# Layer 1 computes its activations already transposed: new PSUM layout, ReLU and hi/lo split straight from PSUM, and new PE/ACT/DVE ordering

A Trainium2 kernel in raw Bass, reviewed for correctness before it was run.

## The reference

~~~python
import numpy as np
import jax
import jax.numpy as jnp
def _softmax(x, axis=-1):
    return jax.nn.softmax(x, axis=axis)
def _gelu(x):
    return jax.nn.gelu(x, approximate=True)
def _silu(x):
    return jax.nn.silu(x)
def _sigmoid(x):
    return jax.nn.sigmoid(x)
def _layernorm(x, axis=-1, eps=1e-05):
    m = jnp.mean(x, axis=axis, keepdims=True)
    v = jnp.var(x, axis=axis, keepdims=True)
    return (x - m) / jnp.sqrt(v + eps)
def _scatter_add(tgt, idx, src, axis=0):
    return tgt.at[idx].add(src)
def _segment_sum(src, seg, n):
    return jax.ops.segment_sum(src, seg, n)
kernel_name = 'mk_dlrm_tower_d1_rec_r8_d074cc'
def setup_inputs(seed: int=0):
    np.random.seed(seed)
    _w = jnp.asarray
    def _rec_inputs():
        import jax
        import jax.numpy as jnp
        _tk = jax.random.key(seed)
        ids = jnp.stack([jax.random.randint(jax.random.fold_in(_tk, 200 + f), (512,), 0, v, jnp.int32) for f, v in enumerate([125000, 12500, 1250, 1000, 1000, 1000, 12500, 1000, 1000, 1250, 1000, 12500, 1250, 1250, 12500, 12500, 1250, 1250, 12500, 12500, 1000, 1250, 12500, 1250, 1000, 1000])], axis=1)
        tbl_0 = 0.05 * jax.random.normal(jax.random.fold_in(_tk, 500 + 0), (125000, 128), jnp.float32)
        tbl_1 = 0.05 * jax.random.normal(jax.random.fold_in(_tk, 500 + 1), (12500, 128), jnp.float32)
        tbl_2 = 0.05 * jax.random.normal(jax.random.fold_in(_tk, 500 + 2), (1250, 128), jnp.float32)
        tbl_3 = 0.05 * jax.random.normal(jax.random.fold_in(_tk, 500 + 3), (1000, 128), jnp.float32)
        tbl_4 = 0.05 * jax.random.normal(jax.random.fold_in(_tk, 500 + 4), (1000, 128), jnp.float32)
        tbl_5 = 0.05 * jax.random.normal(jax.random.fold_in(_tk, 500 + 5), (1000, 128), jnp.float32)
        tbl_6 = 0.05 * jax.random.normal(jax.random.fold_in(_tk, 500 + 6), (12500, 128), jnp.float32)
        tbl_7 = 0.05 * jax.random.normal(jax.random.fold_in(_tk, 500 + 7), (1000, 128), jnp.float32)
        tbl_8 = 0.05 * jax.random.normal(jax.random.fold_in(_tk, 500 + 8), (1000, 128), jnp.float32)
        tbl_9 = 0.05 * jax.random.normal(jax.random.fold_in(_tk, 500 + 9), (1250, 128), jnp.float32)
        tbl_10 = 0.05 * jax.random.normal(jax.random.fold_in(_tk, 500 + 10), (1000, 128), jnp.float32)
        tbl_11 = 0.05 * jax.random.normal(jax.random.fold_in(_tk, 500 + 11), (12500, 128), jnp.float32)
        tbl_12 = 0.05 * jax.random.normal(jax.random.fold_in(_tk, 500 + 12), (1250, 128), jnp.float32)
        tbl_13 = 0.05 * jax.random.normal(jax.random.fold_in(_tk, 500 + 13), (1250, 128), jnp.float32)
        tbl_14 = 0.05 * jax.random.normal(jax.random.fold_in(_tk, 500 + 14), (12500, 128), jnp.float32)
        tbl_15 = 0.05 * jax.random.normal(jax.random.fold_in(_tk, 500 + 15), (12500, 128), jnp.float32)
        tbl_16 = 0.05 * jax.random.normal(jax.random.fold_in(_tk, 500 + 16), (1250, 128), jnp.float32)
        tbl_17 = 0.05 * jax.random.normal(jax.random.fold_in(_tk, 500 + 17), (1250, 128), jnp.float32)
        tbl_18 = 0.05 * jax.random.normal(jax.random.fold_in(_tk, 500 + 18), (12500, 128), jnp.float32)
        tbl_19 = 0.05 * jax.random.normal(jax.random.fold_in(_tk, 500 + 19), (12500, 128), jnp.float32)
        tbl_20 = 0.05 * jax.random.normal(jax.random.fold_in(_tk, 500 + 20), (1000, 128), jnp.float32)
        tbl_21 = 0.05 * jax.random.normal(jax.random.fold_in(_tk, 500 + 21), (1250, 128), jnp.float32)
        tbl_22 = 0.05 * jax.random.normal(jax.random.fold_in(_tk, 500 + 22), (12500, 128), jnp.float32)
        tbl_23 = 0.05 * jax.random.normal(jax.random.fold_in(_tk, 500 + 23), (1250, 128), jnp.float32)
        tbl_24 = 0.05 * jax.random.normal(jax.random.fold_in(_tk, 500 + 24), (1000, 128), jnp.float32)
        tbl_25 = 0.05 * jax.random.normal(jax.random.fold_in(_tk, 500 + 25), (1000, 128), jnp.float32)
        _rk = jax.random.fold_in(_tk, 7)
        r_bottom_output = -0.000520686 + 1.00062 * jax.random.normal(jax.random.fold_in(_rk, 101), (512, 128), jnp.float32)
        W_top1 = 0.0456912 * jax.random.normal(jax.random.fold_in(_tk, 801), (479, 512), jnp.float32)
        W_top2 = 0.0441942 * jax.random.normal(jax.random.fold_in(_tk, 802), (512, 256), jnp.float32)
        W_top3 = 0.0625 * jax.random.normal(jax.random.fold_in(_tk, 803), (256, 1), jnp.float32)
        b_top1 = jnp.zeros((512,), jnp.float32)
        b_top2 = jnp.zeros((256,), jnp.float32)
        return (r_bottom_output, ids, tbl_0, tbl_1, tbl_2, tbl_3, tbl_4, tbl_5, tbl_6, tbl_7, tbl_8, tbl_9, tbl_10, tbl_11, tbl_12, tbl_13, tbl_14, tbl_15, tbl_16, tbl_17, tbl_18, tbl_19, tbl_20, tbl_21, tbl_22, tbl_23, tbl_24, tbl_25, W_top1, b_top1, W_top2, b_top2, W_top3)
    r_bottom_output, ids, tbl_0, tbl_1, tbl_2, tbl_3, tbl_4, tbl_5, tbl_6, tbl_7, tbl_8, tbl_9, tbl_10, tbl_11, tbl_12, tbl_13, tbl_14, tbl_15, tbl_16, tbl_17, tbl_18, tbl_19, tbl_20, tbl_21, tbl_22, tbl_23, tbl_24, tbl_25, W_top1, b_top1, W_top2, b_top2, W_top3 = _rec_inputs()
    def _L0_rec_setup():
        import jax, jax.numpy as jnp
        import numpy as np
        NUM_FEATURES = 27
        _TRIU_I, _TRIU_J = np.triu_indices(NUM_FEATURES, k=1)
        key = jax.random.key(seed)
        k1, k2 = jax.random.split(key)
        bottom_output = jax.random.normal(k1, (2048, 128), dtype=jnp.float32)
        embeddings = jax.random.normal(k2, (2048, 26, 128), dtype=jnp.float32)
        return {'bottom_output': bottom_output, 'embeddings': embeddings}
    _L0_rec_all = _L0_rec_setup()
    _L0_rec_in = {k: v for k, v in _L0_rec_all.items() if k in ()}
    del _L0_rec_all
    return {'r_bottom_output': r_bottom_output, 'ids': ids, 'tbl_0': tbl_0, 'tbl_1': tbl_1, 'tbl_2': tbl_2, 'tbl_3': tbl_3, 'tbl_4': tbl_4, 'tbl_5': tbl_5, 'tbl_6': tbl_6, 'tbl_7': tbl_7, 'tbl_8': tbl_8, 'tbl_9': tbl_9, 'tbl_10': tbl_10, 'tbl_11': tbl_11, 'tbl_12': tbl_12, 'tbl_13': tbl_13, 'tbl_14': tbl_14, 'tbl_15': tbl_15, 'tbl_16': tbl_16, 'tbl_17': tbl_17, 'tbl_18': tbl_18, 'tbl_19': tbl_19, 'tbl_20': tbl_20, 'tbl_21': tbl_21, 'tbl_22': tbl_22, 'tbl_23': tbl_23, 'tbl_24': tbl_24, 'tbl_25': tbl_25, 'W_top1': W_top1, 'b_top1': b_top1, 'W_top2': W_top2, 'b_top2': b_top2, 'W_top3': W_top3}
def reference(r_bottom_output, ids, tbl_0, tbl_1, tbl_2, tbl_3, tbl_4, tbl_5, tbl_6, tbl_7, tbl_8, tbl_9, tbl_10, tbl_11, tbl_12, tbl_13, tbl_14, tbl_15, tbl_16, tbl_17, tbl_18, tbl_19, tbl_20, tbl_21, tbl_22, tbl_23, tbl_24, tbl_25, W_top1, b_top1, W_top2, b_top2, W_top3):
    import jax
    import jax.numpy as jnp
    def _L0_rec_ref(bottom_output, embeddings):
        import jax, jax.numpy as jnp
        import numpy as np
        NUM_FEATURES = 27
        _TRIU_I, _TRIU_J = np.triu_indices(NUM_FEATURES, k=1)
        all_emb = jnp.concatenate([bottom_output[:, None, :], embeddings], axis=1)
        gram = jnp.einsum('bfd,bgd->bfg', all_emb, all_emb)
        return gram[:, _TRIU_I, _TRIU_J]
    e = jnp.stack([tbl_0[ids[:, 0]], tbl_1[ids[:, 1]], tbl_2[ids[:, 2]], tbl_3[ids[:, 3]], tbl_4[ids[:, 4]], tbl_5[ids[:, 5]], tbl_6[ids[:, 6]], tbl_7[ids[:, 7]], tbl_8[ids[:, 8]], tbl_9[ids[:, 9]], tbl_10[ids[:, 10]], tbl_11[ids[:, 11]], tbl_12[ids[:, 12]], tbl_13[ids[:, 13]], tbl_14[ids[:, 14]], tbl_15[ids[:, 15]], tbl_16[ids[:, 16]], tbl_17[ids[:, 17]], tbl_18[ids[:, 18]], tbl_19[ids[:, 19]], tbl_20[ids[:, 20]], tbl_21[ids[:, 21]], tbl_22[ids[:, 22]], tbl_23[ids[:, 23]], tbl_24[ids[:, 24]], tbl_25[ids[:, 25]]], axis=1)
    z = _L0_rec_ref(r_bottom_output, e)
    z = z.reshape(z.shape[0], -1)
    h = jnp.concatenate([z, r_bottom_output], axis=1)
    h = jnp.maximum(h @ W_top1 + b_top1, 0.0)
    h = jnp.maximum(h @ W_top2 + b_top2, 0.0)
    y = h @ W_top3
    return y
_drawn_inputs = setup_inputs
def setup_inputs(seed=0):
    import zlib
    import numpy as np
    out = dict(_drawn_inputs(seed))
    spreads = {'b_top1': (0.0, 0.1), 'b_top2': (0.0, 0.1)}
    factors = {}
    for name, (base, spread) in spreads.items():
        noise = np.random.default_rng([zlib.crc32(name.encode()), seed]).standard_normal(out[name].shape)
        drawn = base * np.exp(spread * noise) if base else spread * noise
        out[name] = jnp.asarray(drawn.astype(out[name].dtype))
    for name, factor in factors.items():
        out[name] = (out[name] * factor).astype(out[name].dtype)
    return out
~~~

## The kernel before

This version passed the check below.

~~~python
import concourse.bass as bass
from concourse import mybir
from contextlib import ExitStack
B = 512
D = 128
TABLES = 26
FEATURES = TABLES + 1
TILES = B // 128
LAST = TILES - 1
GROUPS = 32
BANK_GROUPS = GROUPS // 2
ROWS = COLS = FEATURES - 1
KTILES = 4
FIRST = FEATURES - 4 * KTILES
MOVES = [
    (range(7, 11), 0, 10, 0, 14),
    (range(3, 7), 0, 6, 0, 24),
    (range(1, 3), 0, 2, 0, 30)]
BIAS_QUADRANT, BIAS_ROW = 3, 31
N1, N2 = 512, 256
K2 = N1 // 128
LOOKED_UP = [3, 4, 5, 7, 8, 10, 20, 24, 25]
LOOKED = len(LOOKED_UP)
VOCAB = 1000
VP = 125
VP_MAIN = VP // 16 * 16
VK = VOCAB // VP
FIRST_CHUNKS = 2
RING = 3
HOT_RING = 14
CHUNKS = KTILES + 1 + 2
CHUNK_RING = 2 * RING
SLOT_TABLE = [None] + LOOKED_UP + [f for f in range(TABLES) if f not in LOOKED_UP]
def parts_through(t):
    return t + 1 + sum(halved <= t for halved in (LAST - 1, LAST))
def dve_tiles(i):
    return VK - 1 - i % 2
def act_tiles_before(i):
    return i * VK - sum(dve_tiles(j) for j in range(i))
BANKS = [range(g, min(g + 4, FEATURES)) for g in range(LOOKED + 1, FEATURES, 4)]
def tower(nc, bottom, ids, hot_ids, tables, w1, w2, b2, w3, out):
    fp32, fp32r, i32 = mybir.dt.float32, mybir.dt.float32r, mybir.dt.int32
    ALU, ACT = mybir.AluOpType, mybir.ActivationFunctionType
    ctx = ExitStack()
    with ctx:
        def sb(name, shape, dt=fp32):
            return ctx.enter_context(nc.sbuf_tensor(name, shape, dt))
        def pb(name, shape):
            return ctx.enter_context(nc.psum_tensor(name, shape, fp32))
        def sem(name):
            return ctx.enter_context(nc.semaphore(name))
        idx = sb("idx", [128, TILES * TABLES], i32)
        hot = sb("hot", [128, RING, B], i32)
        row0 = sb("row0", [VP, 1], i32)
        row0f = sb("row0f", [VP, 1])
        minus_k = sb("minus_k", [VP, 2])
        tab = sb("tab", [128, RING, VK, D])
        tab_hi = sb("tab_hi", [VP, 2, VK, D], fp32r)
        tab_lo = sb("tab_lo", [VP, 2, VK, D], fp32r)
        square = sb("square", [VP, B])
        onehot = sb("onehot", [VP, HOT_RING, B], fp32r)
        bot = sb("bot", [128, TILES, D])
        emb = sb("emb", [128, 2, TABLES - LOOKED, D])
        embT = sb("embT", [128, TILES, 128, FEATURES])
        bot_hi = sb("bot_hi", [128, TILES, 128], fp32r)
        bot_lo = sb("bot_lo", [128, TILES, 128], fp32r)
        prod = sb("prod", [128, KTILES, 128])
        stage = sb("stage", [FIRST - 1, FIRST - 1, 128])
        prod_hi = sb("prod_hi", [128, KTILES, 128], fp32r)
        prod_lo = sb("prod_lo", [128, KTILES, 128], fp32r)
        w_hi = sb("w_hi", [128, CHUNKS, N1], fp32r)
        w_lo = sb("w_lo", [128, CHUNKS, N1], fp32r)
        b2s = sb("b2s", [1, N2])
        w3s = sb("w3s", [128, N2])
        b2_hi = sb("b2_hi", [1, N2], fp32r)
        b2_lo = sb("b2_lo", [1, N2], fp32r)
        ones = sb("ones", [128, 128])
        ones_r = sb("ones_r", [1, 128], fp32r)
        ident = sb("ident", [128, 128])
        h1 = sb("h1", [128, N1])
        h1T_hi = sb("h1T_hi", [128, K2, 128], fp32r)
        h1T_lo = sb("h1T_lo", [128, K2, 128], fp32r)
        h2w = sb("h2w", [128, N2])
        y = sb("y", [128, TILES])
        pT = [pb(f"pT{i}", [128, 512]) for i in range(2)]
        pG = [pb(f"pG{i}", [128, 2, 512]) for i in range(2)]
        pH1 = pb("pH1", [128, N1])
        pH2 = pb("pH2", [128, N2])
        s_ids = sem("s_ids")
        s_hotids = [sem(f"s_hotids{i}") for i in range(LOOKED)]
        s_tab = [sem(f"s_tab{i}") for i in range(LOOKED)]
        s_tab0_rest = sem("s_tab0_rest")
        s_bot = sem("s_bot")
        s_w = [sem(f"s_w{c}") for c in range(CHUNKS)]
        s_small = sem("s_small")
        s_b2 = sem("s_b2")
        s_ident0 = sem("s_ident0")
        s_ident = sem("s_ident")
        s_row0 = sem("s_row0")
        s_row0f = sem("s_row0f")
        s_rel = sem("s_rel")
        s_ones = sem("s_ones")
        s_prod1 = sem("s_prod1")
        s_row = [[sem(f"s_row{t}_{k}") for k in range(len(BANKS))] for t in range(TILES)]
        s_tabhi = sem("s_tabhi")
        s_tablo = sem("s_tablo")
        s_hotv = sem("s_hotv")
        s_sq = sem("s_sq")
        s_hota = sem("s_hota")
        s_look = sem("s_look")
        s_lookc = sem("s_lookc")
        s_bank = sem("s_bank")
        s_bankv = sem("s_bankv")
        s_banka = sem("s_banka")
        s_bothi = sem("s_bothi")
        s_botlo = sem("s_botlo")
        s_whi = sem("s_whi")
        s_wlo = sem("s_wlo")
        s_gram = sem("s_gram")
        s_gv = sem("s_gv")
        s_ga = sem("s_ga")
        s_stv = sem("s_stv")
        s_sta = sem("s_sta")
        s_moved = sem("s_moved")
        s_movedp = sem("s_movedp")
        s_phi = sem("s_phi")
        s_plo = sem("s_plo")
        s_l1 = sem("s_l1")
        s_h1 = sem("s_h1")
        s_h1p = sem("s_h1p")
        s_h1hi = sem("s_h1hi")
        s_h1lo = sem("s_h1lo")
        s_l2 = sem("s_l2")
        s_y = sem("s_y")
        s_out = sem("s_out")
        block = ctx.enter_context(nc.Block())
        w1_hi, w1_lo = w_hi[:, 0:KTILES + 1, :], w_lo[:, 0:KTILES + 1, :]
        w2_hi, w2_lo = (w[:, KTILES + 1:, :].rearrange("p c (k n) -> p (c k) n", n=N2) for w in (w_hi, w_lo))
        def bank_slots(t, i):
            slots = BANKS[i]
            return embT[:, t, :, slots[0]:slots[-1] + 1]
        def bank(t, i):
            return pT[(t * len(BANKS) + i) % 2][:, 0:128 * len(BANKS[i])].rearrange(
                "d (f p) -> d f p", p=128)
        def hot_rows(i, k):
            return onehot[:, (i * VK + k) % HOT_RING, :]
        def wait_hot_free(engine, i, k):
            if i * VK + k >= HOT_RING:
                engine.wait_ge(s_look, i * VK + k - HOT_RING + 1)
        def chunk(c):
            table = (LOOKED + (c % CHUNK_RING) // 2) % RING
            return tab[:, table, VK // 2 * (c % 2):VK // 2 * (c % 2 + 1), :].rearrange("p k d -> p (k d)")
        def even(t, i):
            return (t * len(BANKS) + i) % 2 == 0
        def gram_blocks(t):
            return pG[t % 2][:, :, 0:BANK_GROUPS * COLS].rearrange("p b (i c) -> p b i c", c=COLS)
        def h1_turned(t, half):
            return pG[t % 2][:, half, 0:256].rearrange("p (k b) -> p k b", b=128)
        def first_columns(copy, t, halves, quadrants):
            for s in quadrants:
                last = copy(stage[:, :, 64 * halves[0] + s:64 * (halves[-1] + 1):4].rearrange(
                                "p k (b i) -> p b i k", i=BANK_GROUPS),
                            gram_blocks(t)[32 * s:32 * s + FIRST - 1, halves[0]:halves[-1] + 1, :, 0:FIRST - 1])
            return last
        def last_columns(copy, t, halves, quadrants):
            for s in quadrants:
                for j in range(4):
                    first = FIRST + 4 * j
                    rows = first + 3
                    last = copy(prod[32 * j:32 * j + rows, :, 64 * halves[0] + s:64 * (halves[-1] + 1):4].rearrange(
                                    "p k (b i) -> p b i k", i=BANK_GROUPS),
                                gram_blocks(t)[32 * s:32 * s + rows, halves[0]:halves[-1] + 1, :, first - 1:first + 3])
            return last
        def h1_parts(t):
            if t < LAST:
                return [(pH1[:, :], slice(0, N1))]
            return [(pH1[:, 0:N1 // 2], slice(0, N1 // 2)), (pT[1][:, 0:N1 // 2], slice(N1 // 2, N1))]
        def move(engine, moved, columns, f0, f1, j, row):
            engine.dma_start(prod[32 * j + row:32 * j + row + f1 - f0, 0:len(columns), :],
                             stage[f0:f1, columns[0] - 1:columns[-1], :]).then_inc(moved, 16)
        @block.sync
        def _(sp):
            def load_table(i, p0, p1, k0, k1, loaded):
                sp.dma_start(tab[p0:p1, i % RING, k0:k1, :], tables[LOOKED_UP[i]].rearrange(
                    "(p k) d -> p k d", k=VK)[p0:p1, k0:k1, :]).then_inc(loaded, 16)
            def load_lookup(i):
                if i >= RING:
                    sp.wait_ge(s_look, (i - RING + 1) * VK)
                sp.dma_start(hot[:, i % RING, :], hot_ids[i:i + 1, :].broadcast_to([128, B])).then_inc(s_hotids[i], 16)
                load_table(i, 0, VP_MAIN, 0, VK, s_tab[i])
                load_table(i, VP_MAIN, VP, 0, VK, s_tab[i])
            def load_weights(c):
                if c < CHUNK_RING:
                    sp.wait_ge(s_look, (LOOKED - RING + c // 2 + 1) * VK)
                else:
                    sp.wait_ge(s_wlo, c - CHUNK_RING + 1)
                if c <= KTILES:
                    dst, src = chunk(c), w1[:, c, :]
                else:
                    dst = chunk(c).rearrange("p (k n) -> p k n", n=N2)
                    src = w2.rearrange("(k p) n -> p k n", p=128)[:, 2 * (c - KTILES - 1):2 * (c - KTILES), :]
                sp.dma_start(dst, src).then_inc(s_w[c], 16)
            sp.dma_start(idx[:, :], ids.rearrange("(p t) f -> p (t f)", t=TILES)).then_inc(s_ids, 16)
            load_table(0, 0, VP_MAIN, 0, VK // 2, s_tab[0])
            load_table(0, VP_MAIN, VP, 0, VK, s_tab[0])
            load_table(0, 0, VP_MAIN, VK // 2, VK, s_tab0_rest)
            sp.dma_start(bot[:, :, :], bottom.rearrange("(p t) d -> p t d", t=TILES)).then_inc(s_bot, 16)
            load_lookup(1)
            load_lookup(2)
            sp.dma_start(b2s[:, :], b2.unsqueeze(0)).then_inc(s_small, 16)
            sp.dma_start(w3s[:, :], w3.rearrange("n o -> o n").broadcast_to([128, N2])).then_inc(s_small, 16)
            for i in range(RING, LOOKED):
                load_lookup(i)
            for c in range(CHUNKS):
                load_weights(c)
            for t in range(TILES):
                sp.wait_ge(s_stv, parts_through(t))
                sp.wait_ge(s_sta, parts_through(t))
                if t > 0:
                    sp.wait_ge(s_phi, t)
                    sp.wait_ge(s_plo, t)
                for step in MOVES if t < LAST else MOVES[1:]:
                    move(sp, s_moved, *step)
            sp.wait_ge(s_y, TILES)
            sp.dma_start(out.rearrange("(p t) o -> p (t o)", t=TILES), y[:, :]).then_inc(s_out, 16)
            sp.wait_ge(s_out, 16)
        @block.gpsimd
        def _(pool):
            nc.gpsimd.iota(row0[:, :], [[0, 1]], base=0, channel_multiplier=VK).then_inc(s_row0, 1)
            nc.gpsimd.memset(ident[:, :], 0.0).then_inc(s_ident0, 1)
            pool.wait_ge(s_ident0, 1)
            nc.gpsimd.affine_select(out=ident[:, :], in_=ident[:, :], compare_op=ALU.not_equal, fill=1.0,
                                    base=0, pattern=[[-1, 128]], channel_multiplier=1).then_inc(s_ident, 1)
            pool.wait_ge(s_ids, 16)
            for t in range(TILES):
                for i, slots in enumerate(BANKS):
                    if t >= 2:
                        pool.wait_ge(s_bank, 1 + (t - 2) * len(BANKS) + i + 1)
                    for g in slots:
                        f = SLOT_TABLE[g]
                        c = t * TABLES + f
                        nc.gpsimd.indirect_dma_start(
                            out=emb[:, t % 2, g - LOOKED - 1, :], out_offset=None, in_=tables[f],
                            in_offset=bass.IndirectOffsetOnAxis(ap=idx[:, c:c + 1], axis=0),
                        ).then_inc(s_row[t][i], 16)
            pool.wait_ge(s_stv, parts_through(LAST))
            pool.wait_ge(s_sta, parts_through(LAST))
            pool.wait_ge(s_phi, LAST)
            pool.wait_ge(s_plo, LAST)
            move(nc.gpsimd, s_movedp, *MOVES[0])
        @block.vector
        def _(dve):
            def copy_bank(t, i):
                if even(t, i):
                    dve.wait_ge(s_bank, 1 + t * len(BANKS) + i + 1)
                    nc.vector.tensor_copy(bank_slots(t, i), bank(t, i).rearrange("d f p -> d p f")).then_inc(s_bankv, 1)
            def subtract(lo, whole, hi):
                return nc.vector.tensor_tensor(lo, whole, hi, ALU.subtract)
            def low_products(t):
                if t > 0:
                    dve.wait_ge(s_l1, t)
                dve.wait_ge(s_gv, parts_through(t))
                dve.wait_ge(s_phi, t + 1)
                subtract(prod_lo[:, :, :], prod[:, :, :], prod_hi[:, :, :]).then_inc(s_plo, 1)
            def copy_stage(t, halves=(0, 1)):
                dve.wait_ge(s_gram, 2 * t + halves[-1] + 1)
                if t > 0:
                    dve.wait_ge(s_moved, 16 * len(MOVES) * t)
                first_columns(nc.vector.tensor_copy, t, halves, (0, 1)).then_inc(s_stv, 1)
            def copy_products(t, halves=(0, 1)):
                if t == 0:
                    dve.wait_ge(s_prod1, 1)
                else:
                    dve.wait_ge(s_phi, t)
                    dve.wait_ge(s_plo, t)
                last_columns(nc.vector.tensor_copy, t, halves, (0, 1)).then_inc(s_gv, 1)
            def low_weights(c0, c1):
                for c in range(c0, c1):
                    dve.wait_ge(s_whi, c + 1)
                    subtract(w_lo[:, c, :], chunk(c), w_hi[:, c, :]).then_inc(s_wlo, 1)
            def low_h1(t):
                for half in range(2):
                    dve.wait_ge(s_h1hi, 2 * t + half + 1)
                    if t > 0:
                        dve.wait_ge(s_l2, t)
                    subtract(h1T_lo[:, 2 * half:2 * half + 2, :], h1_turned(t, half),
                             h1T_hi[:, 2 * half:2 * half + 2, :]).then_inc(s_h1lo, 1)
            def layer3(t):
                dve.wait_ge(s_l2, t + 1)
                if t > 0:
                    dve.wait_ge(s_y, t)
                nc.vector.scalar_tensor_tensor(out=h2w[:, :], in0=pH2[:, :], scalar=0.0, in1=w3s[:, :],
                                               op0=ALU.max, op1=ALU.mult, accum_out=y[:, t:t + 1]).then_inc(s_y, 1)
            for m in range(2):
                nc.vector.memset(minus_k[:, m:m + 1], -float(VK - 2 + m))
            nc.vector.memset(ones[:, :], 1.0).then_inc(s_ones, 1)
            dve.wait_ge(s_row0, 1)
            nc.vector.tensor_copy(row0f[:, :], row0[:, :]).then_inc(s_row0f, 1)
            dve.wait_ge(s_row0f, 1)
            for i in range(LOOKED):
                dve.wait_ge(s_hotids[i], 16)
                nc.vector.tensor_scalar(hot[0:VP, i % RING, :], hot[0:VP, i % RING, :], row0f[:, :], None,
                                        ALU.subtract).then_inc(s_rel, 1)
                dve.wait_ge(s_rel, i + 1)
                for k in range(dve_tiles(i)):
                    wait_hot_free(dve, i, k)
                    nc.vector.tensor_scalar(hot_rows(i, k), hot[0:VP, i % RING, :], float(k), None,
                                            ALU.is_equal).then_inc(s_hotv, 1)
                dve.wait_ge(s_tabhi, i + 2)
                if i >= 2:
                    dve.wait_ge(s_look, (i - 1) * VK)
                subtract(tab_lo[:, i % 2, :, :], tab[0:VP, i % RING, :, :], tab_hi[:, i % 2, :, :]).then_inc(s_tablo, 1)
                if 2 <= i < 2 + len(BANKS):
                    copy_bank(0, i - 2)
            low_weights(0, FIRST_CHUNKS)
            for i in range(LOOKED - 2, len(BANKS)):
                copy_bank(0, i)
            dve.wait_ge(s_bothi, 1)
            subtract(bot_lo[:, :, :], embT[:, :, :, 0], bot_hi[:, :, :]).then_inc(s_botlo, 1)
            dve.wait_ge(s_small, 32)
            nc.vector.tensor_copy(ones_r[:, :], ones[0:1, :]).then_inc(s_b2, 1)
            nc.vector.tensor_copy(b2_hi[:, :], b2s[:, :]).then_inc(s_b2, 1)
            dve.wait_ge(s_b2, 2)
            subtract(b2_lo[:, :], b2s[:, :], b2_hi[:, :]).then_inc(s_b2, 1)
            copy_bank(1, 0)
            copy_bank(1, 1)
            low_weights(2, 3)
            copy_bank(1, 2)
            copy_bank(1, 3)
            low_weights(3, 4)
            copy_bank(1, 4)
            low_weights(4, KTILES + 1)
            copy_stage(0)
            copy_bank(2, 0)
            copy_bank(2, 1)
            copy_products(0)
            low_products(0)
            copy_stage(1)
            low_weights(KTILES + 1, CHUNKS)
            copy_products(1)
            copy_bank(2, 2)
            low_h1(0)
            copy_bank(2, 3)
            copy_bank(2, 4)
            low_products(1)
            layer3(0)
            copy_stage(2, [0])
            copy_products(2, [0])
            copy_stage(2, [1])
            copy_products(2, [1])
            copy_bank(3, 0)
            copy_bank(3, 1)
            low_h1(1)
            low_products(2)
            copy_bank(3, 2)
            layer3(1)
            copy_bank(3, 3)
            copy_bank(3, 4)
            copy_stage(3, [0])
            copy_products(3, [0])
            low_h1(2)
            copy_stage(3, [1])
            copy_products(3, [1])
            layer3(2)
            low_products(3)
            low_h1(3)
            layer3(3)
        @block.scalar
        def _(act):
            def copy_bank(t, i):
                if not even(t, i):
                    act.wait_ge(s_bank, 1 + t * len(BANKS) + i + 1)
                    nc.scalar.copy(bank_slots(t, i), bank(t, i).rearrange("d f p -> d p f")).then_inc(s_banka, 1)
            def start_lookup(i):
                if i >= 2:
                    act.wait_ge(s_look, (i - 1) * VK)
                step = VK // 2 if i == 0 else VK
                for k in range(0, VK, step):
                    if k == 0:
                        act.wait_ge(s_tab[i], 32)
                    else:
                        act.wait_ge(s_tab0_rest, 16)
                    nc.scalar.copy(tab_hi[:, i % 2, k:k + step, :], tab[0:VP, i % RING, k:k + step, :]).then_inc(s_tabhi, 1)
                act.wait_ge(s_rel, i + 1)
                for k in range(dve_tiles(i), VK):
                    n = act_tiles_before(i) + k - dve_tiles(i)
                    if n > 0:
                        act.wait_ge(s_hota, n)
                    nc.scalar.activation(square[:, :], hot[0:VP, i % RING, :], ACT.Square,
                                         bias=minus_k[:, k - VK + 2:k - VK + 3]).then_inc(s_sq, 1)
                    act.wait_ge(s_sq, n + 1)
                    wait_hot_free(act, i, k)
                    nc.scalar.activation(hot_rows(i, k), square[:, :], ACT.Relu,
                                         bias=ones[0:VP, 0:1], scale=-1.0).then_inc(s_hota, 1)
            def high_weights(c0, c1):
                for c in range(c0, c1):
                    act.wait_ge(s_w[c], 16)
                    nc.scalar.copy(w_hi[:, c, :], chunk(c)).then_inc(s_whi, 1)
            def high_products(t):
                if t > 0:
                    act.wait_ge(s_l1, t)
                act.wait_ge(s_gv, parts_through(t))
                act.wait_ge(s_ga, parts_through(t))
                act.wait_ge(s_moved, 16 * (len(MOVES) * (t + 1) - (t == LAST)))
                if t == LAST:
                    act.wait_ge(s_movedp, 16)
                nc.scalar.copy(prod_hi[:, :, :], prod[:, :, :]).then_inc(s_phi, 1)
            def copy_stage(t, halves=(0, 1)):
                act.wait_ge(s_gram, 2 * t + halves[-1] + 1)
                if t > 0:
                    act.wait_ge(s_moved, 16 * len(MOVES) * t)
                first_columns(nc.scalar.copy, t, halves, (2, 3)).then_inc(s_sta, 1)
            def copy_products(t, halves=(0, 1)):
                if t == 0:
                    act.wait_ge(s_prod1, 1)
                else:
                    act.wait_ge(s_phi, t)
                    act.wait_ge(s_plo, t)
                last_columns(nc.scalar.copy, t, halves, (2, 3)).then_inc(s_ga, 1)
            def relu(t, halves=(0, 1)):
                for half in halves:
                    act.wait_ge(s_l1, t + 1 if t < LAST else t + 1 + half)
                    if t > 0:
                        act.wait_ge(s_h1p, 2 * (t - 1) + half + 1)
                    cols = slice(N1 // 2 * half, N1 // 2 * (half + 1))
                    psum = pH1[:, cols] if t < LAST else h1_parts(t)[half][0]
                    nc.scalar.activation(h1[:, cols], psum, ACT.Relu).then_inc(s_h1, 1)
            def high_h1(t, halves=(0, 1)):
                for half in halves:
                    act.wait_ge(s_h1p, 2 * t + half + 1)
                    if t > 0:
                        act.wait_ge(s_l2, t)
                    nc.scalar.copy(h1T_hi[:, 2 * half:2 * half + 2, :], h1_turned(t, half)).then_inc(s_h1hi, 1)
            act.wait_ge(s_ones, 1)
            nc.scalar.copy(prod[:, :, :], ones[:, :].unsqueeze(1).broadcast_to([128, KTILES, 128])).then_inc(s_prod1, 1)
            act.wait_ge(s_prod1, 1)
            act.dma_start(hot[:, 0, :], hot_ids[0:1, :].broadcast_to([128, B])).then_inc(s_hotids[0], 16)
            start_lookup(0)
            for i in range(LOOKED):
                if i + 1 < LOOKED:
                    start_lookup(i + 1)
                else:
                    high_weights(0, FIRST_CHUNKS)
                if i == 0:
                    act.wait_ge(s_bank, 1)
                    nc.scalar.copy(embT[:, :, :, 0], pT[1][:, :].rearrange("d (t p) -> d t p", p=128)).then_inc(s_banka, 1)
                act.wait_ge(s_look, (i + 1) * VK)
                nc.scalar.copy(embT[:, :, :, 1 + i], pG[i % 2][:, 0, :].rearrange(
                    "d (t p) -> d t p", p=128)).then_inc(s_lookc, 1)
                if 0 < i <= len(BANKS):
                    copy_bank(0, i - 1)
            act.wait_ge(s_banka, 1)
            nc.scalar.copy(bot_hi[:, :, :], embT[:, :, :, 0]).then_inc(s_bothi, 1)
            copy_bank(1, 0)
            copy_bank(1, 1)
            high_weights(2, 3)
            copy_bank(1, 2)
            copy_bank(1, 3)
            high_weights(3, 4)
            copy_bank(1, 4)
            high_weights(4, KTILES + 1)
            copy_stage(0)
            copy_bank(2, 0)
            copy_bank(2, 1)
            copy_products(0)
            high_products(0)
            copy_stage(1)
            high_weights(KTILES + 1, CHUNKS)
            copy_products(1)
            relu(0)
            copy_bank(2, 2)
            high_h1(0)
            copy_bank(2, 3)
            high_products(1)
            copy_bank(2, 4)
            copy_stage(2, [0])
            copy_products(2, [0])
            copy_stage(2, [1])
            copy_products(2, [1])
            relu(1)
            copy_bank(3, 0)
            copy_bank(3, 1)
            high_h1(1)
            high_products(2)
            copy_bank(3, 2)
            copy_bank(3, 3)
            copy_bank(3, 4)
            relu(2)
            copy_stage(3, [0])
            copy_products(3, [0])
            high_h1(2)
            copy_stage(3, [1])
            copy_products(3, [1])
            high_products(3)
            for half in range(2):
                relu(3, [half])
                high_h1(3, [half])
        @block.tensor
        def _(pe):
            def transpose_bank(t, i):
                slots = BANKS[i]
                pe.wait_ge(s_row[t][i], 16 * len(slots))
                n = (t * len(BANKS) + i) // 2
                if not even(t, i):
                    pe.wait_ge(s_banka, 1 + n)
                elif n > 0:
                    pe.wait_ge(s_bankv, n)
                for m, g in enumerate(slots):
                    last = nc.tensor.transpose(bank(t, i)[:, m, :], emb[:, t % 2, g - LOOKED - 1, :], ident[:, :])
                last.then_inc(s_bank, 1)
            def gram(t, half):
                if half == 0:
                    copied = (t + 1) * len(BANKS)
                    pe.wait_ge(s_bankv, (copied + 1) // 2)
                    pe.wait_ge(s_banka, 1 + copied // 2)
                for i in range(BANK_GROUPS):
                    for s in range(4):
                        p = 4 * (half * BANK_GROUPS + i) + s
                        last = nc.tensor.matmul(gram_blocks(t)[32 * s:32 * s + ROWS, half, i, :],
                                                embT[:, t, p, 0:ROWS], embT[:, t, p, 1:FEATURES], start=True, stop=True)
                last.then_inc(s_gram, 1)
            def high_terms(psum, a_hi, b_hi, b_lo, start, ready):
                for k in range(b_hi.shape[1]):
                    ready(k)
                    nc.tensor.matmul(psum, a_hi[:, k, :], b_hi[:, k, :], start=start and k == 0, stop=False)
                    nc.tensor.matmul(psum, a_hi[:, k, :], b_lo[:, k, :], start=False, stop=False)
            def low_terms(psum, a_lo, b_hi, stop, ready):
                K = b_hi.shape[1]
                for k in range(K):
                    ready(k)
                    last = nc.tensor.matmul(psum, a_lo[:, k, :], b_hi[:, k, :], start=False, stop=stop and k == K - 1)
                return last
            def layer1_bottom(t):
                if t == 0:
                    pe.wait_ge(s_wlo, KTILES + 1)
                    pe.wait_ge(s_bothi, 1)
                    pe.wait_ge(s_botlo, 1)
                else:
                    pe.wait_ge(s_h1, 2 * t)
                for psum, cols in h1_parts(t):
                    high_terms(psum, bot_hi[:, t:t + 1, :], w1_hi[:, KTILES:, cols], w1_lo[:, KTILES:, cols], True,
                               lambda k: None)
                    low_terms(psum, bot_lo[:, t:t + 1, :], w1_hi[:, KTILES:, cols], False, lambda k: None)
            def layer1_high(t, part, ks=range(KTILES)):
                psum, cols = part
                k0, k1 = ks[0], ks[-1] + 1
                high_terms(psum, prod_hi[:, k0:k1, :], w1_hi[:, k0:k1, cols], w1_lo[:, k0:k1, cols], False,
                           lambda k: pe.wait_ge(s_phi, t + 1))
            def layer1_low(t, part):
                psum, cols = part
                low_terms(psum, prod_lo, w1_hi[:, 0:KTILES, cols], True,
                          lambda k: pe.wait_ge(s_plo, t + 1)).then_inc(s_l1, 1)
            def layer1_products(t):
                for part in h1_parts(t):
                    layer1_high(t, part)
                    layer1_low(t, part)
            def transpose_h1(t, halves=(0, 1)):
                for half in halves:
                    pe.wait_ge(s_h1, 2 * t + half + 1)
                    for n in range(2):
                        col = 128 * (2 * half + n)
                        last = nc.tensor.transpose(h1_turned(t, half)[:, n, :], h1[:, col:col + 128], ident[:, :])
                    last.then_inc(s_h1p, 1)
            def layer2_high(t, half):
                if half == 0:
                    if t == 0:
                        pe.wait_ge(s_wlo, CHUNKS)
                        pe.wait_ge(s_b2, 3)
                    else:
                        pe.wait_ge(s_y, t)
                    nc.tensor.matmul(pH2[:, :], ones_r[:, :], b2_hi[:, :], start=True, stop=False)
                    nc.tensor.matmul(pH2[:, :], ones_r[:, :], b2_lo[:, :], start=False, stop=False)
                tiles = slice(2 * half, 2 * half + 2)
                high_terms(pH2[:, :], h1T_hi[:, tiles, :], w2_hi[:, tiles, :], w2_lo[:, tiles, :], False,
                           lambda k: pe.wait_ge(s_h1hi, 2 * t + half + 1))
            def layer2_low(t, half):
                tiles = slice(2 * half, 2 * half + 2)
                last = low_terms(pH2[:, :], h1T_lo[:, tiles, :], w2_hi[:, tiles, :], half == 1,
                                 lambda k: pe.wait_ge(s_h1lo, 2 * t + half + 1))
                if half == 1:
                    last.then_inc(s_l2, 1)
            def layer2(t):
                for half in range(2):
                    layer2_high(t, half)
                for half in range(2):
                    layer2_low(t, half)
            for i in range(LOOKED):
                if i >= 2:
                    pe.wait_ge(s_lookc, i - 1)
                for k in range(VK):
                    pe.wait_ge(s_tabhi, i + 1 if i == 0 and k < VK // 2 else i + 2)
                    if k < dve_tiles(i):
                        pe.wait_ge(s_hotv, i * VK - act_tiles_before(i) + k + 1)
                    else:
                        pe.wait_ge(s_hota, act_tiles_before(i) + k - dve_tiles(i) + 1)
                    nc.tensor.matmul(pG[i % 2][:, 0, :], tab_hi[:, i % 2, k, :], hot_rows(i, k),
                                     start=(k == 0), stop=False)
                pe.wait_ge(s_tablo, i + 1)
                for k in range(VK):
                    nc.tensor.matmul(pG[i % 2][:, 0, :], tab_lo[:, i % 2, k, :], hot_rows(i, k),
                                     start=False, stop=(k == VK - 1)).then_inc(s_look, 1)
                if i == 0:
                    pe.wait_ge(s_ident, 1)
                    pe.wait_ge(s_bot, 16)
                    for t in range(TILES):
                        last = nc.tensor.transpose(pT[1][:, 128 * t:128 * (t + 1)], bot[:, t, :], ident[:, :])
                    last.then_inc(s_bank, 1)
                elif i <= len(BANKS):
                    transpose_bank(0, i - 1)
            transpose_bank(1, 0)
            transpose_bank(1, 1)
            pe.wait_ge(s_lookc, LOOKED)
            gram(0, 0)
            transpose_bank(1, 2)
            transpose_bank(1, 3)
            transpose_bank(1, 4)
            gram(0, 1)
            transpose_bank(2, 0)
            transpose_bank(2, 1)
            gram(1, 0)
            layer1_bottom(0)
            gram(1, 1)
            layer1_products(0)
            transpose_bank(2, 2)
            transpose_h1(0)
            transpose_bank(2, 3)
            layer2(0)
            transpose_bank(2, 4)
            gram(2, 0)
            layer1_bottom(1)
            gram(2, 1)
            layer1_products(1)
            transpose_bank(3, 0)
            transpose_bank(3, 1)
            transpose_h1(1)
            layer2(1)
            transpose_bank(3, 2)
            layer1_bottom(2)
            whole, = h1_parts(2)
            layer1_high(2, whole, range(0, 2))
            transpose_bank(3, 3)
            layer1_high(2, whole, range(2, 3))
            transpose_bank(3, 4)
            layer1_high(2, whole, range(3, 4))
            layer1_low(2, whole)
            gram(3, 0)
            transpose_h1(2)
            gram(3, 1)
            layer2(2)
            layer1_bottom(3)
            first, second = h1_parts(3)
            layer1_high(3, first)
            layer1_low(3, first)
            layer1_high(3, second)
            transpose_h1(3, [0])
            layer1_low(3, second)
            layer2_high(3, 0)
            transpose_h1(3, [1])
            layer2_low(3, 0)
            layer2_high(3, 1)
            layer2_low(3, 1)
def weight_rows():
    import numpy as np
    zero = FEATURES * (FEATURES - 1) // 2 + D + 1
    feature = [0] + [f + 1 for f in SLOT_TABLE[1:]]
    rows = np.full((4, 32, KTILES + 1), zero)
    place = {(f, g): ((g - FIRST) // 4, f, (g - FIRST) % 4) for g in range(FIRST, FEATURES) for f in range(g)}
    for columns, f0, f1, j, row in MOVES:
        place.update({(f, g): (j, row + f - f0, k) for k, g in enumerate(columns) for f in range(f0, min(f1, g))})
    for (f, g), at in place.items():
        a, b = sorted((feature[f], feature[g]))
        rows[at] = a * (2 * FEATURES - a - 1) // 2 + b - a - 1
    rows[BIAS_QUADRANT, BIAS_ROW, 0] = zero - 1
    rows = rows.reshape(128, KTILES + 1)
    rows[:, KTILES] = zero - 1 - D + np.arange(D)
    return rows
def kernel(**inputs):
    import numpy as np
    import concourse.bacc as bacc
    from concourse import mybir
    from concourse.bass_utils import run_bass_kernel_spmd as run
    nc = bacc.Bacc("TRN2", target_bir_lowering=False, num_devices=1)
    w1 = np.asarray(inputs["W_top1"])
    b1 = np.asarray(inputs["b_top1"])
    ids = np.asarray(inputs["ids"])
    arrays = {"bottom": inputs["r_bottom_output"], "ids": ids}
    arrays["hot_ids"] = ids.reshape(128, TILES, TABLES).transpose(2, 1, 0)[LOOKED_UP].reshape(LOOKED, B)
    arrays.update({f"tbl_{f}": inputs[f"tbl_{f}"] for f in range(TABLES)})
    arrays["w1"] = np.concatenate([w1, b1[None], np.zeros_like(b1[None])])[weight_rows()]
    arrays.update({"w2": inputs["W_top2"], "b2": inputs["b_top2"], "w3": inputs["W_top3"]})
    arrays = {name: np.ascontiguousarray(a) for name, a in arrays.items()}
    aps = {name: nc.dram_tensor(name, a.shape, mybir.dt.from_np(a.dtype), kind="ExternalInput").ap()
           for name, a in arrays.items()}
    out = nc.dram_tensor("out", (B, 1), mybir.dt.float32, kind="ExternalOutput").ap()
    tower(nc, aps["bottom"], aps["ids"], aps["hot_ids"], [aps[f"tbl_{f}"] for f in range(TABLES)],
          aps["w1"], aps["w2"], aps["b2"], aps["w3"], out)
    r = run(nc, [arrays], core_ids=[0])
    return r.results[0]["out"]
~~~

## The change

Layer 1 now uses the weights as the stationary operand and the products as the moving operand, so PSUM directly holds h1 transposed, in four 128-row chunks. This removes the h1 buffer in SBUF, the PE transposes and the separate ReLU pass. ScalarE applies ReLU while it rounds the high part out of PSUM, and VectorE forms the low part as max(x, 0) minus that high part in one instruction. The last tile keeps its two halves in two banks, so its evacuation overlaps the remaining matmuls.

~~~diff
--- before.py
+++ after.py
@@ -76,9 +76,8 @@
         b2_lo = sb("b2_lo", [1, N2], fp32r)
         ones = sb("ones", [128, 128])
         ones_r = sb("ones_r", [1, 128], fp32r)
         ident = sb("ident", [128, 128])
-        h1 = sb("h1", [128, N1])
         h1T_hi = sb("h1T_hi", [128, K2, 128], fp32r)
         h1T_lo = sb("h1T_lo", [128, K2, 128], fp32r)
         h2w = sb("h2w", [128, N2])
         y = sb("y", [128, TILES])
@@ -125,10 +124,8 @@
         s_movedp = sem("s_movedp")
         s_phi = sem("s_phi")
         s_plo = sem("s_plo")
         s_l1 = sem("s_l1")
-        s_h1 = sem("s_h1")
-        s_h1p = sem("s_h1p")
         s_h1hi = sem("s_h1hi")
         s_h1lo = sem("s_h1lo")
         s_l2 = sem("s_l2")
         s_y = sem("s_y")
@@ -153,10 +150,8 @@
         def even(t, i):
             return (t * len(BANKS) + i) % 2 == 0
         def gram_blocks(t):
             return pG[t % 2][:, :, 0:BANK_GROUPS * COLS].rearrange("p b (i c) -> p b i c", c=COLS)
-        def h1_turned(t, half):
-            return pG[t % 2][:, half, 0:256].rearrange("p (k b) -> p k b", b=128)
         def first_columns(copy, t, halves, quadrants):
             for s in quadrants:
                 last = copy(stage[:, :, 64 * halves[0] + s:64 * (halves[-1] + 1):4].rearrange(
                                 "p k (b i) -> p b i k", i=BANK_GROUPS),
@@ -170,12 +165,12 @@
                     last = copy(prod[32 * j:32 * j + rows, :, 64 * halves[0] + s:64 * (halves[-1] + 1):4].rearrange(
                                     "p k (b i) -> p b i k", i=BANK_GROUPS),
                                 gram_blocks(t)[32 * s:32 * s + rows, halves[0]:halves[-1] + 1, :, first - 1:first + 3])
             return last
-        def h1_parts(t):
-            if t < LAST:
-                return [(pH1[:, :], slice(0, N1))]
-            return [(pH1[:, 0:N1 // 2], slice(0, N1 // 2)), (pT[1][:, 0:N1 // 2], slice(N1 // 2, N1))]
+        def h1_half(t, half):
+            bank = pT[1] if t == LAST and half == 1 else pH1
+            first = 0 if t == LAST else N1 // 2 * half
+            return bank[:, first:first + N1 // 2].rearrange("p (c b) -> p c b", b=128)
         def move(engine, moved, columns, f0, f1, j, row):
             engine.dma_start(prod[32 * j + row:32 * j + row + f1 - f0, 0:len(columns), :],
                              stage[f0:f1, columns[0] - 1:columns[-1], :]).then_inc(moved, 16)
         @block.sync
@@ -257,9 +252,9 @@
             def subtract(lo, whole, hi):
                 return nc.vector.tensor_tensor(lo, whole, hi, ALU.subtract)
             def low_products(t):
                 if t > 0:
-                    dve.wait_ge(s_l1, t)
+                    dve.wait_ge(s_l1, 2 * t)
                 dve.wait_ge(s_gv, parts_through(t))
                 dve.wait_ge(s_phi, t + 1)
                 subtract(prod_lo[:, :, :], prod[:, :, :], prod_hi[:, :, :]).then_inc(s_plo, 1)
             def copy_stage(t, halves=(0, 1)):
@@ -282,10 +277,11 @@
                 for half in range(2):
                     dve.wait_ge(s_h1hi, 2 * t + half + 1)
                     if t > 0:
                         dve.wait_ge(s_l2, t)
-                    subtract(h1T_lo[:, 2 * half:2 * half + 2, :], h1_turned(t, half),
-                             h1T_hi[:, 2 * half:2 * half + 2, :]).then_inc(s_h1lo, 1)
+                    nc.vector.scalar_tensor_tensor(out=h1T_lo[:, 2 * half:2 * half + 2, :], in0=h1_half(t, half), scalar=0.0,
+                                                   in1=h1T_hi[:, 2 * half:2 * half + 2, :], op0=ALU.max,
+                                                   op1=ALU.subtract).then_inc(s_h1lo, 1)
             def layer3(t):
                 dve.wait_ge(s_l2, t + 1)
                 if t > 0:
                     dve.wait_ge(s_y, t)
@@ -397,9 +393,9 @@
                     act.wait_ge(s_w[c], 16)
                     nc.scalar.copy(w_hi[:, c, :], chunk(c)).then_inc(s_whi, 1)
             def high_products(t):
                 if t > 0:
-                    act.wait_ge(s_l1, t)
+                    act.wait_ge(s_l1, 2 * t)
                 act.wait_ge(s_gv, parts_through(t))
                 act.wait_ge(s_ga, parts_through(t))
                 act.wait_ge(s_moved, 16 * (len(MOVES) * (t + 1) - (t == LAST)))
                 if t == LAST:
@@ -416,22 +412,15 @@
                 else:
                     act.wait_ge(s_phi, t)
                     act.wait_ge(s_plo, t)
                 last_columns(nc.scalar.copy, t, halves, (2, 3)).then_inc(s_ga, 1)
-            def relu(t, halves=(0, 1)):
-                for half in halves:
-                    act.wait_ge(s_l1, t + 1 if t < LAST else t + 1 + half)
-                    if t > 0:
-                        act.wait_ge(s_h1p, 2 * (t - 1) + half + 1)
-                    cols = slice(N1 // 2 * half, N1 // 2 * (half + 1))
-                    psum = pH1[:, cols] if t < LAST else h1_parts(t)[half][0]
-                    nc.scalar.activation(h1[:, cols], psum, ACT.Relu).then_inc(s_h1, 1)
-            def high_h1(t, halves=(0, 1)):
-                for half in halves:
-                    act.wait_ge(s_h1p, 2 * t + half + 1)
+            def high_h1(t):
+                for half in range(2):
+                    act.wait_ge(s_l1, 2 * t + 2 if t < LAST else 2 * t + half + 1)
                     if t > 0:
                         act.wait_ge(s_l2, t)
-                    nc.scalar.copy(h1T_hi[:, 2 * half:2 * half + 2, :], h1_turned(t, half)).then_inc(s_h1hi, 1)
+                    nc.scalar.activation(h1T_hi[:, 2 * half:2 * half + 2, :], h1_half(t, half),
+                                         ACT.Relu).then_inc(s_h1hi, 1)
             act.wait_ge(s_ones, 1)
             nc.scalar.copy(prod[:, :, :], ones[:, :].unsqueeze(1).broadcast_to([128, KTILES, 128])).then_inc(s_prod1, 1)
             act.wait_ge(s_prod1, 1)
             act.dma_start(hot[:, 0, :], hot_ids[0:1, :].broadcast_to([128, B])).then_inc(s_hotids[0], 16)
@@ -466,9 +455,8 @@
             high_products(0)
             copy_stage(1)
             high_weights(KTILES + 1, CHUNKS)
             copy_products(1)
-            relu(0)
             copy_bank(2, 2)
             high_h1(0)
             copy_bank(2, 3)
             high_products(1)
@@ -476,26 +464,22 @@
             copy_stage(2, [0])
             copy_products(2, [0])
             copy_stage(2, [1])
             copy_products(2, [1])
-            relu(1)
             copy_bank(3, 0)
             copy_bank(3, 1)
             high_h1(1)
             high_products(2)
             copy_bank(3, 2)
             copy_bank(3, 3)
             copy_bank(3, 4)
-            relu(2)
             copy_stage(3, [0])
             copy_products(3, [0])
             high_h1(2)
             copy_stage(3, [1])
             copy_products(3, [1])
             high_products(3)
-            for half in range(2):
-                relu(3, [half])
-                high_h1(3, [half])
+            high_h1(3)
         @block.tensor
         def _(pe):
             def transpose_bank(t, i):
                 slots = BANKS[i]
@@ -529,39 +513,44 @@
                 for k in range(K):
                     ready(k)
                     last = nc.tensor.matmul(psum, a_lo[:, k, :], b_hi[:, k, :], start=False, stop=stop and k == K - 1)
                 return last
+            def chunks(half):
+                return [(m, slice(128 * (2 * half + m), 128 * (2 * half + m + 1))) for m in range(2)]
             def layer1_bottom(t):
                 if t == 0:
                     pe.wait_ge(s_wlo, KTILES + 1)
                     pe.wait_ge(s_bothi, 1)
                     pe.wait_ge(s_botlo, 1)
                 else:
-                    pe.wait_ge(s_h1, 2 * t)
-                for psum, cols in h1_parts(t):
-                    high_terms(psum, bot_hi[:, t:t + 1, :], w1_hi[:, KTILES:, cols], w1_lo[:, KTILES:, cols], True,
-                               lambda k: None)
-                    low_terms(psum, bot_lo[:, t:t + 1, :], w1_hi[:, KTILES:, cols], False, lambda k: None)
-            def layer1_high(t, part, ks=range(KTILES)):
-                psum, cols = part
-                k0, k1 = ks[0], ks[-1] + 1
-                high_terms(psum, prod_hi[:, k0:k1, :], w1_hi[:, k0:k1, cols], w1_lo[:, k0:k1, cols], False,
-                           lambda k: pe.wait_ge(s_phi, t + 1))
-            def layer1_low(t, part):
-                psum, cols = part
-                low_terms(psum, prod_lo, w1_hi[:, 0:KTILES, cols], True,
-                          lambda k: pe.wait_ge(s_plo, t + 1)).then_inc(s_l1, 1)
+                    pe.wait_ge(s_h1hi, 2 * t)
+                    pe.wait_ge(s_h1lo, 2 * t)
+                for half in range(2):
+                    for m, cols in chunks(half):
+                        psum = h1_half(t, half)[:, m, :]
+                        nc.tensor.matmul(psum, w1_hi[:, KTILES, cols], bot_hi[:, t, :],
+                                         start=m == 0 and (half == 0 or t == LAST), stop=False)
+                        nc.tensor.matmul(psum, w1_lo[:, KTILES, cols], bot_hi[:, t, :], start=False, stop=False)
+                        nc.tensor.matmul(psum, w1_hi[:, KTILES, cols], bot_lo[:, t, :], start=False, stop=False)
+            def layer1_high(t, half):
+                pe.wait_ge(s_phi, t + 1)
+                for m, cols in chunks(half):
+                    psum = h1_half(t, half)[:, m, :]
+                    for k in range(KTILES):
+                        nc.tensor.matmul(psum, w1_hi[:, k, cols], prod_hi[:, k, :], start=False, stop=False)
+                        nc.tensor.matmul(psum, w1_lo[:, k, cols], prod_hi[:, k, :], start=False, stop=False)
+            def layer1_low(t, half):
+                pe.wait_ge(s_plo, t + 1)
+                for m, cols in chunks(half):
+                    psum = h1_half(t, half)[:, m, :]
+                    for k in range(KTILES):
+                        last = nc.tensor.matmul(psum, w1_hi[:, k, cols], prod_lo[:, k, :], start=False,
+                                                stop=k == KTILES - 1 and m == 1 and (half == 1 or t == LAST))
+                last.then_inc(s_l1, 1)
             def layer1_products(t):
-                for part in h1_parts(t):
-                    layer1_high(t, part)
-                    layer1_low(t, part)
-            def transpose_h1(t, halves=(0, 1)):
-                for half in halves:
-                    pe.wait_ge(s_h1, 2 * t + half + 1)
-                    for n in range(2):
-                        col = 128 * (2 * half + n)
-                        last = nc.tensor.transpose(h1_turned(t, half)[:, n, :], h1[:, col:col + 128], ident[:, :])
-                    last.then_inc(s_h1p, 1)
+                for half in range(2):
+                    layer1_high(t, half)
+                    layer1_low(t, half)
             def layer2_high(t, half):
                 if half == 0:
                     if t == 0:
                         pe.wait_ge(s_wlo, CHUNKS)
@@ -621,9 +610,8 @@
             layer1_bottom(0)
             gram(1, 1)
             layer1_products(0)
             transpose_bank(2, 2)
-            transpose_h1(0)
             transpose_bank(2, 3)
             layer2(0)
             transpose_bank(2, 4)
             gram(2, 0)
@@ -631,32 +619,23 @@
             gram(2, 1)
             layer1_products(1)
             transpose_bank(3, 0)
             transpose_bank(3, 1)
-            transpose_h1(1)
             layer2(1)
             transpose_bank(3, 2)
             layer1_bottom(2)
-            whole, = h1_parts(2)
-            layer1_high(2, whole, range(0, 2))
+            layer1_high(2, 0)
             transpose_bank(3, 3)
-            layer1_high(2, whole, range(2, 3))
+            layer1_low(2, 0)
             transpose_bank(3, 4)
-            layer1_high(2, whole, range(3, 4))
-            layer1_low(2, whole)
+            layer1_high(2, 1)
+            layer1_low(2, 1)
             gram(3, 0)
-            transpose_h1(2)
             gram(3, 1)
             layer2(2)
             layer1_bottom(3)
-            first, second = h1_parts(3)
-            layer1_high(3, first)
-            layer1_low(3, first)
-            layer1_high(3, second)
-            transpose_h1(3, [0])
-            layer1_low(3, second)
+            layer1_products(3)
             layer2_high(3, 0)
-            transpose_h1(3, [1])
             layer2_low(3, 0)
             layer2_high(3, 1)
             layer2_low(3, 1)
 def weight_rows():
~~~

## The check

The check is the build for the chip, then a run in the instruction-level simulator with its race detector on. The run must end, and the outputs must be finite and agree with the reference within bounds. The ways it can end:

A. it passes
B. a data race: two accesses to the same memory (SBUF, PSUM or DRAM) that nothing orders, a PSUM bank conflict among them
C. a semaphore race: a wait that different increments can meet, or an increment or clear that is not ordered with a wait and can change what the wait sees
D. deadlock or hang: instructions wait on each other for ever, whether the build finds the cycle, the simulator stops, or the run times out
E. NaN or inf turns up in an output or on the way
F. wrong values: finite, but they differ from the reference by more than the check allows
G. a read of memory that was never written or still holds another tile's data, or an access out of bounds
H. the build refuses the kernel: no space, an operand or instruction that the hardware rules do not allow, or a check of the builder such as low-precision accumulation
I. the chip stops the program with an error

## The review, before the run

**ACT and DVE on pH1 (least trusted).** For `t < LAST`, `h1_half` puts both halves in the one bank `pH1`.
- ACT waits for `2 * t + 2` and then reads half 0 and half 1 back to back.
- DVE starts half 0 at `s_h1hi >= 2 * t + 1`, while ACT may still be reading half 1. Both reads span all 128 partitions of one bank, and nothing orders them.
- Before the change the halves lay in separate banks, `pG[t % 2][:, half, ...]`.
- The PSUM page of the Trainium skill counts ScalarE-read against VectorE-read on one bank and quadrant as a collision, so this is a real hazard on silicon.
- The bytes are disjoint and both accesses are reads, so an ordinary data-race rule has nothing to report.
- The earlier version already let ACT and DVE read one pG bank together in `copy_stage`, though in different quadrants. A rule that forbids any two engines in a bank is therefore excluded; a quadrant-aware read/read rule is not.
- A DVE wait for `2 * t + 2` when `t < LAST` would remove the doubt.

**PE against readers of pH1.** `layer1_bottom(t)` waits for `s_h1hi >= 2t` and `s_h1lo >= 2t`, so all four reads of the previous tile are finished. For `t < LAST` no reader starts before both `layer1_low` calls are done. For the last tile, half 0 is in pH1 and half 1 in pT[1], so PE writes one bank while ACT and DVE read the other.

**pT[1] reuse.** The last transposed bank has index 19, is odd and is copied by ACT. `gram(3, 0)` waits for `s_banka >= 11` before `layer1_bottom(3)` overwrites pT[1]. Safe.

**pG reuse without the old h1 waits.** `gram(2, 0)` follows `layer1_products(0)`, which waits for `s_phi >= 1`. That increment follows `s_gv`, `s_ga` and `s_moved`, so every reader of pG[0] is done. `gram(3, 0)` is covered the same way by `s_phi >= 2`.

**Accumulation bits.** `start=m == 0 and (half == 0 or t == LAST)` issues one clearing matmul per bank per tile. The other chunks use disjoint columns, find their bits clear and overwrite, which is an idiom the skill's PSUM page allows. The last tile starts pH1 and pT[1] separately. Each bank gets one `stop`, on its final matmul and before any read.

**Counts.** `s_l1` rises by two per tile, to 8.
- `low_products` and `high_products` wait for `2 * t`, which covers every read of `prod_lo` and `prod_hi` by the previous tile.
- `high_h1(3)` waits for 7 and then 8.
- `s_h1hi` and `s_h1lo` rise by two per tile, matching the unchanged layer 2 waits.

**h1T reuse.** Both writers wait for `s_l2 >= t`. `layer2_low` waits for `s_h1lo` before `s_l2` rises, so DVE's reads of `h1T_hi` are covered too.

**Deadlock.** The three programs were walked in order.
- `layer2(0)` needs `high_h1(0)` and `low_h1(0)`, which need only `s_l1 >= 2`.
- `layer2(2)` needs `high_h1(2)`, which follows `copy_products(3, [0])` and needs `s_gram >= 7`.
- `layer1_products(3)` needs `s_phi >= 4`, whose inputs come from `gram(3, 1)` and the moves.

No cycle was found.

**Layout and shapes.** The stationary `w1_hi[:, k, cols]` is [128, 128] and the moving operand is [128, 128], so the output is [n, batch]. Chunk `2 * half + m` lands in `h1T[:, 2 * half + m, :]`, the K order that w2 uses. No reference to `h1`, `s_h1`, `s_h1p`, `h1_turned` or `h1_parts` remains.

**Operands and numerics.** The new `scalar_tensor_tensor` has one PSUM and one SBUF input; that pairing already appears in `layer3`. fp32r outputs from Relu and from DVE subtraction were in use before. The same three hi/lo terms are summed, and the bias still enters through its product row. `max(x, 0) - hi` matches ACT's ReLU.

Chances: A 58%, B 32%, C 1%, D 2%, E 1%, F 2%, G 2%, H 2%, I 0%.

Forecast: A

## The result

The version failed with a data race.

~~~text
PsumBankConflict: PSUM bank conflict (core 0): DVE READ(pH1) and the earlier Activation READ(pH1) both use PSUM bank 6, partitions 0-31, and nothing orders them: the earlier instruction is Activation instruction #85 and engine DVE is only synchronized with Activation instructions through #84. Two engines may not access one 2048-byte PSUM bank within the same 32-partition quadrant at the same time, reads included and whether or not their bytes overlap (here partitions 0-127 on Activation and 0-127 on DVE): the bank is one single-ported RAM per partition and the hardware does not arbitrate. On trn2 the NEFF runs to completion and NRT reports TRAINIUM_NC_ERROR_TYPE_PSUM_COLLISION (NRT_EXEC_COMPLETED_WITH_ERR, code 1004), a colliding read can return corrupted data and a colliding Activation or DVE write is mostly dropped; measured for every pairing of a PE write, an Activation read or write and a DVE read or write in one block, clean across quadrants and across banks. Order the two with a semaphore wait, or put them on different banks. (neuron-cc's scheduler fences such pairs, in a pass concourse does not run; Tile serializes the accesses to each PSUM bank.)
Prior Instruction I-881 : ACT Activation wait:S[s_l1]>=2 out=[dt.float32r@h1T_hi_set+256:[[512, 128], [1, 256]]] in=[dt.float32@pH1_set+256:[[512, 128], [1, 256]], 0, 1, 0] func=ActivationFunctionType.Relu  update:S[s_h1hi]++1
Current Instruction I-589 : DVE TensorScalarPtr wait:S[s_h1hi]>=1 out=[dt.float32r@h1T_lo_set:[[512, 128], [1, 256]]] in=[dt.float32@pH1_set:[[512, 128], [1, 256]], 0, dt.float32r@h1T_hi_set:[[512, 128], [1, 256]]] op0=AluOpType.max reverse0=False op1=AluOpType.subtract reverse1=False apply_transpose=False is_tensor_scalar_addr=False is_scalar_tensor_tensor=True is_tensor_tensor_scan=False negate_second_output=False  update:S[s_h1lo]++1
~~~

## The repair

A later version passed the same check. Against the failing version:

~~~diff
--- before.py
+++ after.py
@@ -275,7 +275,7 @@
                     subtract(w_lo[:, c, :], chunk(c), w_hi[:, c, :]).then_inc(s_wlo, 1)
             def low_h1(t):
                 for half in range(2):
-                    dve.wait_ge(s_h1hi, 2 * t + half + 1)
+                    dve.wait_ge(s_h1hi, 2 * t + 2 if t < LAST else 2 * t + half + 1)
                     if t > 0:
                         dve.wait_ge(s_l2, t)
                     nc.vector.scalar_tensor_tensor(out=h1T_lo[:, 2 * half:2 * half + 2, :], in0=h1_half(t, half), scalar=0.0,
~~~

## Why

The fault is in how `low_h1` and `high_h1` share the bank that the change moved h1 into.

**Where the two halves live.** `pH1` is `pb("pH1", [128, N1])` with `N1 = 512`. That is 512 fp32 values, or 2048 bytes, per partition: one whole PSUM bank, which the message calls bank 6. For `t < LAST` the new `h1_half` takes `bank = pH1` and `first = N1 // 2 * half`. Half 0 is columns 0–255 and half 1 is columns 256–511 of that one bank. Both span all 128 partitions, so they share all four quadrants.

**What orders the readers.** In `high_h1(0)`, ScalarE waits for `2 * t + 2 if t < LAST else 2 * t + half + 1`, which is `s_l1 >= 2`, for each half. It then reads half 0 and half 1 back to back and adds one to `s_h1hi` after each. In `low_h1(0)`, VectorE waits for `dve.wait_ge(s_h1hi, 2 * t + half + 1)`, which is 1 for half 0. The value 1 proves only that ScalarE's half-0 read has completed. ScalarE's half-1 read may be running when VectorE starts to read half 0.

**The message, matched to trips.** The prior instruction waits for `S[s_l1]>=2` and reads `pH1_set+256`, so it is tile 0, half 1. The current one waits for `S[s_h1hi]>=1` and reads `pH1_set` from its start, so it is tile 0, half 0. The tool says that DVE is synchronized with Activation only through #84 while the conflicting read is #85. By code order #84 is ScalarE's half-0 read, the one whose increment VectorE waited for.

By the same arithmetic, tiles 1 and 2 have the same gap, with DVE waits of 3 and 5. The run stopped at tile 0, so they were not reported. VectorE's half-1 read was always ordered, because its wait is already `2 * t + 2`.

**Why this wait was safe before.** The wait line in `low_h1` did not change; its operand did. Earlier it read `h1_turned(t, half)`, which is `pG[t % 2][:, half, 0:256]`. `pG` is `[128, 2, 512]`, so `half` selected a bank, and the two engines sat in different banks.

**The repair.** The one changed line makes VectorE wait for `2 * t + 2 if t < LAST else 2 * t + half + 1`. Only `high_h1` increments `s_h1hi`, two per tile, so `2 * t + 2` is reached only after both ScalarE reads of the tile have completed. That is a true ordering, so it cures the fault; the price is that VectorE's half 0 no longer overlaps ScalarE's half 1. It closes no cycle, since `high_h1` waits only for `s_l1` and `s_l2`, and the repaired version passed.

The last tile keeps the finer wait. There `h1_half` puts half 0 in `pH1` and half 1 in `pT[1]`, which are separate banks.

The repair touches nothing else. The operand swap in layer 1, the single `start` per bank, the doubled `s_l1` counts, the removal of `s_h1` and `s_h1p` and the new `scalar_tensor_tensor` all stand in the passing version. The evidence does not show how long the two reads would overlap on hardware.

## On a chip

Yes, if the two reads overlap in time, which the code invites because both may start as soon as ScalarE's half-0 read ends. The PSUM page of the Trainium skill reports ScalarE-read against VectorE-read on one bank and quadrant, disjoint columns included, as a measured collision: the run ends with status 1004 and the colliding readers mostly get wrong data. The tool message gives the same status and says that a colliding read can return corrupted data; no run of this kernel on a chip is shown.

## The review in hindsight

The review found the exact pair, bank and wait, and named the wait that became the repair: "A DVE wait for `2 * t + 2` when `t < LAST` would remove the doubt." It still forecast A, giving B 32%.

The step that went wrong is the weight given to "The bytes are disjoint and both accesses are reads, so an ordinary data-race rule has nothing to report." That is true of a rule that compares bytes and ignores read against read, but outcome B of the check counts a PSUM bank conflict as a data race. For PSUM the unit is bank by 32-partition quadrant, reads included, as the skill page cited in the bullet just before it in the review states.

The code pointed the same way. `copy_stage` and `copy_products` give VectorE quadrants `(0, 1)` and ScalarE `(2, 3)`. The earlier h1 halves lay in two banks of `pG`, and the last tile still splits its halves over `pH1` and `pT[1]`. The review noted that a quadrant-aware read/read rule was not excluded, so the passing history was no evidence against the fault. A hazard real on silicon, with no line of code to close it, should have decided the forecast.

The other conclusions hold up: the rest of the change passes with that single line repaired.

## What to carry to other kernels

When a change moves a PSUM operand, map it again to bank and 32-partition quadrant, and recheck every wait around it, including the lines the diff leaves alone. Disjoint columns and read-only access do not separate two engines in one bank and quadrant: they need a semaphore order, different banks or different quadrants. A wait that counts only the first half of a tile says nothing about the other engine's later access to the second half, so check whether the two halves share a bank and quadrant.
